# A change to a kernel

A Trainium2 kernel in Tile for eight cores. Each change is traced through the code before it is run; then its result is given, and at the end why.

## The inputs

From the reference program:

~~~python
kernel_name = 'mk_decoder_preln_d1_seqx_r8_fc4bb7'
~~~

The reference program's inputs, by name, type and shape, before any split over the cores:

~~~text
x: bfloat16 [32, 128, 128]
ctx_1024: bfloat16 [32, 77, 128]
L0_attn_Wq: bfloat16 [128, 128]
L0_attn_bq: bfloat16 [128]
L0_attn_Wk: bfloat16 [128, 128]
L0_attn_bk: bfloat16 [128]
L0_attn_Wv: bfloat16 [128, 128]
L0_attn_bv: bfloat16 [128]
L0_attn_Wo: bfloat16 [128, 128]
L0_attn_bo: bfloat16 [128]
L0_attn_m: bfloat16 [16]
L0_xattn_fm_w: bfloat16 [8, 8]
L0_xattn_fm_b: bfloat16 [8]
L0_xattn_fc_w: bfloat16 [128, 256]
L0_xattn_fc_b: bfloat16 [128]
L0_ffn_router_w: bfloat16 [16, 128]
L0_ffn_gate_up_proj: bfloat16 [16, 128, 256]
L0_ffn_down_proj: bfloat16 [16, 128, 128]
L0_ffn_shared_gate_w: bfloat16 [512, 128]
L0_ffn_shared_up_w: bfloat16 [512, 128]
L0_ffn_shared_down_w: bfloat16 [128, 512]
~~~

## The kernel

This version passes the check below.

~~~python
from contextlib import ExitStack
from concourse import mybir
import concourse.bass as bass
AF = mybir.ActivationFunctionType
ALU = mybir.AluOpType
DT = mybir.dt
AX = mybir.AxisListType
F32, F16, BF16 = DT.float32, DT.float16, DT.bfloat16
B, T, D, H, K = 4, 128, 128, 16, 77
SHIFT_LN2 = 6
SH = SHIFT_LN2 * 0.6931471805599453
SSCALE = 2.0 ** (2 * SHIFT_LN2) / 128.0 ** 0.5
OFFSET = 70.0
def input_shard_spec():
    ax = ("core_a", "core_b", "hbm")
    return {"x": (ax, None, None), "ctx_1024": (ax, None, None)}
def fv(ap, dims, off=0):
    return bass.AP(ap.tensor, ap.offset + off, [ap.ap[0]] + [list(d) for d in dims])
def kernel(tc, ins, outs):
    nc = tc.nc
    ins = {k: v[:] for k, v in ins.items()}
    x, ctxi = ins["x"], ins["ctx_1024"]
    V, S, P, G = nc.vector, nc.scalar, nc.tensor, nc.gpsimd
    out = outs[0][:]
    with tc.sbuf_pool(name="cst", bufs=1) as cp, tc.sbuf_pool(name="wk", bufs=1) as wp, \
            tc.psum_pool(name="ps", bufs=1) as ps, ExitStack() as late:
        early = ExitStack()
        px = early.enter_context(tc.psum_pool(name="px", bufs=1))
        pf = []
        def ct(shape, dt, name):
            return cp.tile(shape, dt, name=name)
        sfx = [""]
        kept = {}
        def kt_(shape, dt, name):
            if name not in kept:
                kept[name] = ct(shape, dt, name)
            return kept[name]
        def wt(shape, dt, name, bufs=2):
            return wp.tile(shape, dt, name=name + sfx[0], bufs=1 if sfx[0] else bufs)
        def pa(shape=(128, 512), dt=F32):
            return ps.tile(list(shape), dt, name="pa", bufs=2, tag="pa")
        def pp():
            return px.tile([128, 2, 512], F32, name="pp", bufs=2, tag="pp")
        def gt(shape=(128, 512), dt=F32):
            return pf[0].tile(list(shape), dt, name="gt", bufs=2, tag="gt")
        def sb(shape=(128, 512), dt=F32):
            return pf[0].tile(list(shape), dt, name="sb", bufs=2, tag="sb")
        def switch_psum():
            early.close()
            pf.append(late.enter_context(tc.psum_pool(name="pf", bufs=1)))
        pm = pa
        xt = [ct([128, 2, D], BF16, f"xt{h}") for h in range(2)]
        wqkv = ct([128, 3 * D], BF16, "wqkv")
        brow = ct([1, 3 * D], BF16, "brow")
        cx = ct([K, B, D], BF16, "cx")
        fmw = ct([8, 8], BF16, "fmw")
        fmb = ct([1, 8], BF16, "fmb")
        mrow = ct([1, H], BF16, "mrow")
        wo = ct([128, D], BF16, "wo")
        bo = ct([1, D], BF16, "bo")
        fcb = ct([1, D], BF16, "fcb")
        fcw = ct([128, 256], BF16, "fcw")
        rwt = ct([16, D], BF16, "rwt")
        sgw = ct([128, 4, D], BF16, "sgw")
        suw = ct([128, 4, D], BF16, "suw")
        sdw = ct([128, 4 * D], BF16, "sdw")
        wgu = ct([128, 16, 256], BF16, "wgu")
        wdn = ct([128, 16, 128], BF16, "wdn")
        dma = nc.sync.dma_start
        dma2 = nc.scalar.dma_start
        xr = x.rearrange("b t f -> t b f")
        dma(out=xt[0][:], in_=xr[:, 0:2, :])
        dma(out=brow[:, 0:D], in_=ins["L0_attn_bq"].unsqueeze(0))
        for i, n in enumerate(("q", "k", "v")):
            dma(out=wqkv[:, i * D:(i + 1) * D], in_=ins[f"L0_attn_W{n}"])
        dma(out=cx[:], in_=ctxi.rearrange("b t f -> t b f"))
        dma(out=wo[:], in_=ins["L0_attn_Wo"])
        dma(out=bo[:], in_=ins["L0_attn_bo"].unsqueeze(0))
        dma(out=fcb[:], in_=ins["L0_xattn_fc_b"].unsqueeze(0))
        dma(out=fcw[:], in_=ins["L0_xattn_fc_w"])
        dma(out=rwt[:], in_=ins["L0_ffn_router_w"])
        dma(out=sgw[:], in_=ins["L0_ffn_shared_gate_w"].rearrange("(c p) h -> p c h", p=128))
        dma(out=suw[:], in_=ins["L0_ffn_shared_up_w"].rearrange("(c p) h -> p c h", p=128))
        dma(out=sdw[:], in_=ins["L0_ffn_shared_down_w"])
        dma(out=wgu[:], in_=ins["L0_ffn_gate_up_proj"].rearrange("e h f -> h e f"))
        dma(out=wdn[:], in_=ins["L0_ffn_down_proj"].rearrange("e f h -> f e h"))
        ones32 = ct([128, 128], F32, "ones32")
        onesr = ct([1, 128], BF16, "onesr")
        nh = ct([128, 4], F32, "nh")
        offc = ct([128, 1], F32, "offc")
        LNN = 4.852030263919617
        nln = ct([1, 1], F32, "nln")
        warm = ct([128, 1], F32, "warm")
        identf = ct([128, 128], F32, "identf")
        idh = ct([128, 128], F16, "idh")
        idb = ct([128, 128], BF16, "idb")
        nex = ct([128, 4], F32, "nex")
        one = ct([128, 1], F32, "one")
        def consts():
            V.memset(nh[:], -0.5)
            V.memset(ones32[:], 1.0)
            V.memset(onesr[:], 1.0)
            V.memset(offc[:], OFFSET)
            V.memset(nln[:], -0.5 * LNN)
            G.affine_select(out=identf[:], in_=ones32[:], compare_op=ALU.is_equal, fill=0.0, base=0,
                            pattern=[[-1, 128]], channel_multiplier=1)
            for i, n in enumerate(("k", "v"), 1):
                G.dma_start(out=brow[:, i * D:(i + 1) * D], in_=ins[f"L0_attn_b{n}"].unsqueeze(0))
            dma2(out=xt[1][:], in_=xr[:, 2:4, :])
            dma2(out=fmw[:], in_=ins["L0_xattn_fm_w"])
            S.activation(warm[:], nh[:, 0:1], AF.Exp)
            dma2(out=fmb[:], in_=ins["L0_xattn_fm_b"].unsqueeze(0))
            dma2(out=mrow[:], in_=ins["L0_attn_m"].unsqueeze(0))
            V.tensor_copy(idh[:], identf[:])
            V.tensor_copy(idb[:], identf[:])
        hm8 = ct([128, H], F32, "hm8")
        par = ct([128, 2], F32, "par")
        par8 = ct([128, 2, 4], F32, "par8")
        io = ct([128, 16], F32, "io")
        mSH = ct([128, 1], F32, "mSH")
        vf = [ct([K, 2, H, 17], F16, f"vf{h}") for h in range(2)]
        wf = ct([128, H, 16], BF16, "wf")
        wf2 = wf[:].rearrange("p h e -> p (h e)")
        bcol = ct([128, 1], F32, "bcol")
        browf = ct([1, 16, 16], BF16, "browf")
        maskS = ct([128, H, 8], F32, "maskS")
        kf = [ct([128, B, K], F16, f"kf{g}") for g in range(2)]
        kblk = [ct([128, B, 2, K], F16, f"kb{g}") for g in range(2)]
        cxT = ct([128, B, K], BF16, "cxT")
        fcT = ct([128, 2, D], BF16, "fcT")
        rw = ct([128, 16], BF16, "rw")
        sgT, suT, sdT = [ct([128, 4, D], BF16, n) for n in ("sgT", "suT", "sdT")]
        def prep_pool():
            G.affine_select(out=hm8[:], in_=ones32[:, :H], compare_op=ALU.is_ge, fill=0.0, base=0,
                            pattern=[[-8, H]], channel_multiplier=1)
            G.affine_select(out=hm8[:], in_=hm8[:], compare_op=ALU.is_ge, fill=0.0, base=7,
                            pattern=[[8, H]], channel_multiplier=-1)
            for pr in range(2):
                G.affine_select(out=par8[:, pr, :], in_=ones32[:, :4], compare_op=ALU.is_ge, fill=0.0,
                                base=-16 * pr, pattern=[[-32, 4]], channel_multiplier=1)
                G.affine_select(out=par8[:, pr, :], in_=par8[:, pr, :], compare_op=ALU.is_ge, fill=0.0,
                                base=16 * pr + 15, pattern=[[32, 4]], channel_multiplier=-1)
            G.memset(mSH[:], -SH)
            G.memset(one[:], 1.0)
            G.iota(nex[:], pattern=[[4, 4]], base=-13, channel_multiplier=0, allow_small_or_imprecise_dtypes=True)
            G.iota(io[:], pattern=[[-1, 16]], base=16, channel_multiplier=0, allow_small_or_imprecise_dtypes=True)
        def prep_vf():
            for h in range(2):
                G.memset(vf[h][:].rearrange("p b h e -> p (b h e)"), 2.0 ** -SHIFT_LN2)
        def prep_par():
            V.tensor_reduce(par[:], par8[:], AX.X, ALU.add)
        scps = {}
        def sc_a():
            sm = ct([1, H], F32, "sm")
            S.activation(sm[:], mrow[:], AF.Tanh, scale=0.5)
            sm3 = ct([1, H], F32, "sm3")
            S.activation(sm3[:], sm[:], AF.Exp, scale=-0.5 * LNN, bias=nln[:])
            scps["sm3"] = sm3
        def sc_p():
            sm3 = scps["sm3"]
            scps[0] = pm()
            P.matmul(scps[0][:, :H], ones32[0:1, :], sm3[:], start=True, stop=True)
        def sc_b():
            hs8 = ct([128, H], F32, "hs8")
            V.tensor_tensor(hs8[:], scps[0][:, :H], hm8[:], ALU.mult)
            G.tensor_copy(maskS[:], fv(hs8[:], [(1, 16), (0, 8)]))
        fwT = ct([8, 16], BF16, "fwT")
        rep = ct([8, 128], BF16, "rep")
        brf = ct([1, 16], F32, "brf")
        def fm_t():
            fwp = scps["fw"] = pm((128, 1024), BF16)
            P.transpose(fwp[:8, :8], fmw[:], idb[:8, :8])
        def fm_a():
            fwp = scps["fw"]
            V.tensor_copy(fwT[:, 0:8], fwp[:8, :8])
            V.tensor_scalar(fwT[:, 8:16], fwp[:8, :8], -1.0, None, ALU.mult)
        def fm_g():
            G.tensor_copy(fv(rep[:], [(8, 16), (1, 8)]), fv(idb[:8, :8], [(0, 16), (1, 8)]))
            G.tensor_copy(brf[:, 0:8], fmb[:])
            G.tensor_scalar(brf[:, 8:16], fmb[:], -1.0, None, ALU.mult)
            G.tensor_copy(browf[:], fv(brf[:], [(0, 16), (1, 16)]))
        def fm_b():
            wfp = pm()
            P.matmul(wfp[:, :16], rep[:], fwT[:], start=True, stop=True, skip_group_check=True)
            P.matmul(wfp[:, 16:17], browf[:, 0:8, :].rearrange("p h e -> p (h e)"), onesr[:, 0:1], start=True, stop=True,
                     skip_group_check=True)
            V.tensor_scalar(bcol[:], wfp[:, 16:17], -SH, None, ALU.add)
            V.tensor_tensor(wf[:], fv(wfp[:], [(0, 16), (1, 16)]), fv(hm8[:], [(1, 16), (0, 16)]), ALU.mult)
        def prep_cxT():
            tp = pa((128, 1024), BF16)
            for b in range(B):
                P.transpose(tp[:, b * 78:b * 78 + 77], cx[:, b, :], idb[:K, :K])
            act_copy(cxT[:], fv(tp[:], [(78, 4), (1, 77)]))
        def prep_k(g):
            kp = pa()
            P.matmul(kp[:, :B * K], wf2[:, g * 128:(g + 1) * 128], cxT[:].rearrange("p b k -> p (b k)"),
                     start=True, stop=True)
            S.activation(kf[g][:].rearrange("p b k -> p (b k)"), kp[:, :B * K], AF.Exp, bias=bcol[:])
        def prep_kd(g):
            km = ct([128, B], F16, f"km{g}")
            V.tensor_reduce(km[:], kf[g][:], AX.X, ALU.max)
            kd = ct([128, B, K], F16, f"kd{g}")
            G.tensor_tensor(kd[:], kf[g][:], fv(km[:], [(1, B), (0, K)]), ALU.subtract)
            return kd
        def prep_kb(g, kd):
            for pr in range(2):
                V.tensor_scalar(kblk[g][:, :, pr, :], kd[:], par[:, pr:pr + 1], None, ALU.mult)
        def prep_v(b2):
            vp = pa()
            P.matmul(vp[:K, :], onesr[:, :K], fv(browf[:], [(0, 2), (1, 256)]), start=True, stop=False,
                     skip_group_check=True)
            for j in range(2):
                b = b2 * 2 + j
                P.matmul(vp[:K, j * 256:(j + 1) * 256], cxT[:, b, :], wf2, start=False, stop=(j == 1),
                         skip_group_check=True)
            S.activation(vf[b2][:, :, :, 0:16], vp[:K, :].rearrange("p (b h e) -> p b h e", b=2, h=16),
                         AF.Exp, bias=mSH[:K, :])
        def prep_fcT():
            tp = pa((128, 1024), BF16)
            for c in range(2):
                P.transpose(tp[:, c * 128:(c + 1) * 128], fcw[:, c * 128:(c + 1) * 128], idb[:])
            P.transpose(tp[:, 256:272], rwt[:], idb[:16, :16])
            S.activation(fcT[:].rearrange("p c f -> p (c f)"), tp[:, 0:256], AF.Copy)
            S.activation(rw[:], tp[:, 256:272], AF.Copy)
        def sw_t(k):
            src, dst, sc = ((sgw[:].rearrange("p c h -> p (c h)"), sgT, 1.0),
                            (suw[:].rearrange("p c h -> p (c h)"), suT, 1.0), (sdw[:], sdT, 1.0))[k]
            tp = sb((128, 1024), BF16) if k else pa((128, 1024), BF16)
            for c in range(4):
                P.transpose(tp[:, c * 128:(c + 1) * 128], src[:, c * 128:(c + 1) * 128], idb[:])
            return tp, dst
        def sw_c(k, td, ev=None):
            tp, dst = td
            (ev or act_copy)(dst[:].rearrange("p c f -> p (c f)"), tp[:, 0:512])
        def prep_sw(k, ev=None):
            sw_c(k, sw_t(k), ev)
        R = [ps.tile([128, 2, D], F32, name=f"R{h}", bufs=1)[:] for h in range(2)]
        def ln_bn(src, name):
            st = wt([128, 2, 6], F32, name + "st")
            for j in range(2):
                V.bn_stats(st[:, j, :], src[:, j, :])
            return st
        def ln_ag(st, name):
            mv = wt([128, 2, 2], F32, name + "mv")
            for j in range(2):
                V.bn_aggr(mv[:, j, :], st[:, j, :])
            return mv
        def ln_stats(src, name):
            st = wt([128, 2, 6], F32, name + "st")
            mv = wt([128, 2, 2], F32, name + "mv")
            for j in range(2):
                V.bn_stats(st[:, j, :], src[:, j, :])
            for j in range(2):
                V.bn_aggr(mv[:, j, :], st[:, j, :])
            return mv
        def rs_pool(mv, name):
            ve = wt([128, 2], F32, name + "lv")
            V.tensor_scalar(ve[:], mv[:, :, 1], 1e-5, None, ALU.add)
            rs = wt([128, 2], F32, name + "rs")
            G.tensor_tensor(rs[:], ve[:], nh[:, :2], ALU.pow)
            return rs
        def ln_norm(src, mv, rs, name):
            xn = wt([128, 2, D], F16, name + "xn")
            for j in range(2):
                V.tensor_scalar(xn[:, j, :], src[:, j, :], mv[:, j, 0:1], rs[:, j:j + 1], ALU.subtract, ALU.mult)
            return xn
        def tposed(src, name, eng=None, o=None, tp=None):
            tp = tp or pa((128, 1024), F16)
            for j in range(2):
                P.transpose(tp[:, j * 128:(j + 1) * 128], src[:, j, :], idh[:])
            if o is None:
                o = wt([128, 256], F16, name)
            (eng or S.copy)(o[:], tp[:, :256])
            return o
        def act_copy(o, i, scale=1.0):
            S.activation(o, i, AF.Copy, scale=scale)
        qks, qTs, mms = {}, {}, {}
        def qk_bias(h):
            qks[h] = pp()
            for j in range(2):
                P.matmul(qks[h][:, j, 0:384], onesr[:], brow[:], start=True, stop=False, skip_group_check=True)
        def at_norm(h):
            mv = ln_stats(xt[h], "l1")
            return mv, rs_pool(mv, "l1")
        def at_xn(h, st):
            return ln_norm(xt[h], st[0], st[1], "l1")
        def at_T(xn):
            return tposed(xn, "xnT", act_copy)
        n2s, vvs, qkhs = {}, {}, {}
        def at_qkv(h, xnT):
            qk = qks[h]
            for j in range(2):
                P.matmul(qk[:, j, 0:384], xnT[:, j * 128:(j + 1) * 128], wqkv[:], start=False, stop=True,
                         skip_group_check=True)
            sq = wt([128, 2, 256], F32, "sq")
            S.activation(sq[:], qk[:, :, 0:256], AF.Square)
            n2s[h] = sq
        n2, rns = {}, {}
        def at_n2(h):
            n2[h] = wt([128, 64], F32, f"n2{h}")
            V.tensor_reduce(n2[h][:], n2s[h][:].rearrange("p b (h d) -> p (b h) d", d=8), AX.X, ALU.add)
        def at_rn():
            n2c, yi, rn = {}, {}, rns
            for h in range(2):
                n2c[h] = wt([128, 64], F32, f"n2c{h}")
                V.tensor_scalar(n2c[h][:], n2[h][:], 1e-24, None, ALU.max)
            for h in range(2):
                yi[h] = wt([128, 64], DT.int32, f"yi{h}")
                V.tensor_scalar(yi[h][:], n2c[h][:].bitcast(DT.int32), -0.5, 1597463007.0, ALU.mult, ALU.add)
                rn[h] = yi[h][:].bitcast(F32)
            t1, t2 = {}, {}
            for st in range(2):
                for h in range(2):
                    t1[h] = wt([128, 64], F32, f"nt1{st}{h}")
                    V.scalar_tensor_tensor(t1[h][:], n2c[h][:], -0.5, rn[h], ALU.mult, ALU.mult)
                for h in range(2):
                    t2[h] = wt([128, 64], F32, f"nt2{st}{h}")
                    V.tensor_tensor(t2[h][:], t1[h][:], rn[h], ALU.mult)
                for h in range(2):
                    r2 = wt([128, 64], F32, f"nr{st}{h}")
                    V.scalar_tensor_tensor(r2[:], t2[h][:], 1.5, rn[h], ALU.add, ALU.mult)
                    rn[h] = r2[:]
        def at_hat(h, k):
            hat = qkhs[h, k] = wt([128, 2, D], F16, f"hat{k}")
            V.tensor_tensor(hat[:].rearrange("p b (h d) -> p b h d", d=8),
                            fv(qks[h][:], [(512, 2), (8, 16), (1, 8)], off=128 * k),
                            fv(rns[h], [(32, 2), (1, 16), (0, 8)], off=16 * k), ALU.mult)
        def at_vv(h):
            vv = wt([128, 2, D], F16, "vv")
            S.activation(vv[:], qks[h][:, :, 256:384], AF.Copy)
            vvs[h] = vv
        stps = {}
        def at_S(h):
            stp = stps[h] = pa()
            for j in range(2):
                P.matmul(stp[:, j * 128:(j + 1) * 128], vvs[h][:, j, :], qkhs[h, 1][:, j, :], start=True, stop=True)
        def at_stm(h):
            stm = wt([128, 2, D], F16, "stm")
            V.tensor_tensor(stm[:], stps[h][:, :256].rearrange("p (b f) -> p b f", b=2),
                            fv(maskS[:], [(0, 2), (1, 128)]), ALU.mult)
            return stm
        def at_qT(h):
            tp = pp()[:].rearrange("p b f -> p (b f)").bitcast(F16)
            qTs[h] = tposed(qkhs[h, 0], None, act_copy, ct([128, 256], F16, f"qT{h}"), tp)
        def at_M(h, stm):
            mp = pa()
            for j in range(2):
                P.matmul(mp[:, j * 128:(j + 1) * 128], stm[:, j, :], wo[:], start=True, stop=True)
            mms[h] = ct([128, 2, D], F16, f"mm{h}")
            S.activation(mms[h][:].rearrange("p b f -> p (b f)"), mp[:, :256], AF.Copy)
        def pairs(h, dst):
            return h == 0 and dst is R[0]
        def add_pairs(b, lhs, off, rhs, start, stop, paired=False):
            for j in range(2):
                ls = fv(lhs, [(1, 64)], off=off + 64 * j) if paired else fv(lhs, [(2, 64)], off=off + j)
                P.matmul(R[0][64 * b:64 * b + 64, j, :], ls, rhs, start=start and j == 0,
                         stop=stop, skip_group_check=True)
        def x_bo(dst, h):
            if pairs(h, dst):
                for b in range(2):
                    add_pairs(b, idb[:], 0, xt[h][:, b, :], start=True, stop=False)
            else:
                P.matmul(dst, idb[:], xt[h][:], start=True, stop=False, skip_group_check=True)
            P.matmul(dst, onesr[:], fv(bo[:], [(0, 2), (1, D)]), start=False, stop=False, skip_group_check=True)
        def attn_add(dst, h):
            for j in range(2):
                if pairs(h, dst):
                    add_pairs(j, qTs[h][:], j * 128, mms[h][:, j, :], start=False, stop=True)
                    continue
                P.matmul(dst[:, j, :], qTs[h][:, j * 128:(j + 1) * 128], mms[h][:, j, :], start=False, stop=True,
                         skip_group_check=True)
        def x_fcb(h):
            P.matmul(R[h], onesr[:], fv(fcb[:], [(0, 2), (1, D)]), start=False, stop=False, skip_group_check=True)
        qf = {}
        def ln2_a(h):
            mv = ln_stats(R[h], "l2")
            return mv, rs_pool(mv, "l2")
        qps = {}
        def ln2_n(h, x1n, ev=None, then=None):
            x1T = tposed(x1n, "x1T", ev or act_copy)
            if then:
                then()
            qp = qps[h] = pa()
            for g in range(2):
                P.matmul(qp[:, g * 256:(g + 1) * 256], wf2[:, g * 128:(g + 1) * 128], x1T[:], start=True, stop=True,
                         skip_group_check=True)
        def ln2_q(h):
            qf[h] = wt([128, 2, 256], F16, "qf")
            S.activation(qf[h][:].rearrange("p g t -> p (g t)"), qps[h][:], AF.Exp, bias=bcol[:])
        pts, ovs, ohs, dcs = {}, {}, {}, {}
        def scores(b, pi, kk, shift=None):
            def q(i, g):
                qg = qf[b // 2][32 * i:32 * i + 32, g, :]
                return fv(qg, [(128, 2), (1, 64)], off=64 * b) if b < 2 else qg[:, (b - 2) * 128:(b - 1) * 128]
            sc = pp()
            for s in range(4):
                g, pr = divmod(s, 2)
                for ii in range(2):
                    i = 2 * pi + ii
                    P.matmul(sc[:K, ii, s * 128:(s + 1) * 128], kk[g][32 * i:32 * i + 32, b, pr, :],
                             q(i, g), start=(s == 0), stop=(shift is None),
                             skip_group_check=True)
            if shift is not None:
                for s in range(4):
                    for ii in range(2):
                        P.matmul(sc[:K, ii, s * 128:(s + 1) * 128], fv(shift[:], [(0, K)], off=4 * (2 * pi + ii) + s),
                                 idh[:], start=False, stop=True, skip_group_check=True)
            pts[b, pi] = wt([K, 8, 128], BF16, "pt", 4)
            if shift is None:
                S.activation(pts[b, pi][:].rearrange("p s t -> p (s t)"), sc[:K, :, :].rearrange("p i c -> p (i c)"),
                             AF.Exp, scale=SSCALE, bias=offc[:K, :])
            else:
                S.activation(pts[b, pi][:].rearrange("p s t -> p (s t)"), sc[:K, :, :].rearrange("p i c -> p (i c)"),
                             AF.Exp, scale=SSCALE)
        def xpv(b, pi):
            if pi == 0:
                ovs[b] = gt() if b == 3 else pa()
            ov = ovs[b]
            for i in (2 * pi, 2 * pi + 1):
                for s in range(4):
                    h = 8 * (s // 2) + 2 * i + s % 2
                    P.matmul(ov[:, h * 17:(h + 1) * 17], pts[b, pi][:, 4 * (i % 2) + s, :], vf[b // 2][:, b % 2, h, :],
                             start=True, stop=True, skip_group_check=True)
        def xnorm(b, part=False, hooks=()):
            ov = ovs[b]
            if b % 2 == 0:
                dcs[b // 2] = wt([128, 2, 16], F32, "dc")
            dc = dcs[b // 2][:, b % 2, :]
            V.tensor_scalar(dc, fv(ov[:], [(17, 16)], off=16), 1e-36, None, ALU.max)
            for hk in hooks:
                hk()
            rc = wt([128, 16], F32, "rc")
            V.reciprocal(rc[:], dc)
            rcs[b] = rc
            if not part:
                xoh(b)
        rcs = {}
        def xoh(b):
            ov, rc = ovs[b], rcs[b]
            oh = wt([128, 16, 16], F16, "oh")
            V.tensor_tensor(oh[:], fv(ov[:], [(17, 16), (1, 16)]), fv(rc[:], [(1, 16), (0, 16)]), ALU.mult)
            ohs[b] = oh
        def xfc(b, ev=None):
            oh = ohs[b]
            ot = pa((128, 1024), F16)
            for g in range(2):
                P.transpose(ot[:, g * 128:(g + 1) * 128], oh[:, g * 8:(g + 1) * 8, :].rearrange("p h e -> p (h e)"),
                            idh[:])
            oT = wt([128, 256], F16, "oT")
            (ev or V.tensor_copy)(oT[:], ot[:, :256])
            oTs[b] = oT
        oTs = {}
        def xadd(b):
            oT = oTs[b]
            for g in range(2):
                if b < 2:
                    add_pairs(b, oT[:], g * 128, fcT[:, g, :], start=False, stop=True, paired=True)
                    continue
                P.matmul(R[b // 2][:, b % 2, :], oT[:, g * 128:(g + 1) * 128], fcT[:, g, :], start=False, stop=True,
                         skip_group_check=True)
        ck = []
        def check_m(h):
            if h == 0:
                ck.append(wt([128, 2], F32, "dm"))
            V.tensor_reduce(ck[0][:, h:h + 1], dcs[h][:].rearrange("p b e -> p (b e)"), AX.X, ALU.min)
        def check_i():
            dm = ck.pop()
            vi = wt([128, 2], F32, "vi")
            V.tensor_scalar(vi[:], dm[:], 1e-34, None, ALU.is_lt)
            ck.append(vi)
        def check_p():
            vi = ck.pop()
            cp_ = gt()
            ck.append(cp_)
            for h in range(2):
                P.matmul(cp_[:1, 0:1], vi[:, h:h + 1], ones32[:, 0:1], start=(h == 0), stop=(h == 1))
        def check_f():
            cp_ = ck.pop()
            fl = wt([1, 1], DT.int32, "fl")
            V.tensor_scalar(fl[:], cp_[:1, 0:1], 1.0, None, ALU.min)
            ck.append(fl)
        def redo(fl):
            cnt = nc.values_load(fl[0:1, 0:1], min_val=0, max_val=1)
            with tc.If(cnt > 0):
                sfx[0] = "_r"
                qa = wt([128, B, 2, 128], F16, "qa")
                va = wt([K, B, H * 17], F16, "va")
                oa = wt([128, B, 256], F16, "oa")
                for h in range(2):
                    for g in range(2):
                        for b in range(2):
                            src = qf[h][:, g, :]
                            src = fv(src, [(128, 2), (1, 64)], off=64 * b) if h == 0 else fv(src, [(64, 2), (1, 64)], off=128 * b)
                            V.tensor_copy(qa[:, 2 * h + b, g, :].rearrange("p (j t) -> p j t", j=2), src)
                    V.tensor_copy(va[:, 2 * h:2 * h + 2, :], vf[h][:].rearrange("p b h e -> p b (h e)"))
                    x_bo(R[h], h)
                    attn_add(R[h], h)
                    x_fcb(h)
                with tc.For_i(0, B) as b:
                    kt = [wt([128, 2, K], F16, f"kt{g}") for g in range(2)]
                    q = wt([128, 2, 128], F16, "qb")
                    v = wt([K, H * 17], F16, "vb")
                    V.tensor_copy(q[:], qa[:, bass.ds(b, 1), :, :].rearrange("p b g t -> p (b g) t"))
                    V.tensor_copy(v[:], va[:, bass.ds(b, 1), :].rearrange("p b e -> p (b e)"))
                    for g in range(2):
                        for pr in range(2):
                            V.tensor_scalar(kt[g][:, pr, :], kf[g][:, bass.ds(b, 1), :].rearrange("p b k -> p (b k)"),
                                            par[:, pr:pr + 1], None, ALU.mult)
                    negm = wt([128, 16], F16, "negm")
                    for i in range(4):
                        at = pa()
                        for g in range(2):
                            P.matmul(at[:, g * 154:(g + 1) * 154], q[32 * i:32 * i + 32, g, :],
                                     kt[g][32 * i:32 * i + 32, :, :].rearrange("p r k -> p (r k)"),
                                     start=True, stop=True, skip_group_check=True)
                        V.tensor_reduce(negm[:, 4 * i:4 * i + 4], at[:, :308].rearrange("p (s k) -> p s k", k=K),
                                        AX.X, ALU.max, negate=True)
                    ov = pa()
                    for pi in range(2):
                        sc = [gt(), gt()]
                        for s in range(4):
                            g, pr = divmod(s, 2)
                            for ii in range(2):
                                i = 2 * pi + ii
                                P.matmul(sc[ii][:K, s * 128:(s + 1) * 128], kt[g][32 * i:32 * i + 32, pr, :],
                                         q[32 * i:32 * i + 32, g, :], start=(s == 0), stop=False, skip_group_check=True)
                        for s in range(4):
                            for ii in range(2):
                                P.matmul(sc[ii][:K, s * 128:(s + 1) * 128],
                                         fv(negm[:], [(0, K)], off=4 * (2 * pi + ii) + s),
                                         idh[:], start=False, stop=True, skip_group_check=True)
                        pt = wt([K, 8, 128], BF16, "pt")
                        for ii in range(2):
                            S.activation(pt[:, 4 * ii:4 * ii + 4, :].rearrange("p s t -> p (s t)"), sc[ii][:K, :],
                                         AF.Exp, scale=SSCALE)
                        for k in range(8):
                            i, s = 2 * pi + k // 4, k % 4
                            h = 8 * (s // 2) + 2 * i + s % 2
                            P.matmul(ov[:, h * 17:(h + 1) * 17], pt[:, k, :], v[:, h * 17:(h + 1) * 17],
                                     start=True, stop=True, skip_group_check=True)
                    rc = wt([128, 16], F32, "rc")
                    V.reciprocal(rc[:], fv(ov[:], [(17, 16)], off=16))
                    oh = wt([128, 16, 16], F16, "oh")
                    V.tensor_tensor(oh[:], fv(ov[:], [(17, 16), (1, 16)]), fv(rc[:], [(1, 16), (0, 16)]), ALU.mult)
                    ot = pa((128, 1024), F16)
                    for g in range(2):
                        P.transpose(ot[:, g * 128:(g + 1) * 128],
                                    oh[:, g * 8:(g + 1) * 8, :].rearrange("p h e -> p (h e)"), idh[:])
                    V.tensor_copy(oa[:, bass.ds(b, 1), :].rearrange("p b e -> p (b e)"), ot[:, :256])
                for b in range(B):
                    for g in range(2):
                        if b < 2:
                            add_pairs(b, oa[:], b * 256 + g * 128, fcT[:, g, :], start=False, stop=True,
                                      paired=True)
                            continue
                        P.matmul(R[b // 2][:, b % 2, :], oa[:, b, g * 128:(g + 1) * 128], fcT[:, g, :], start=False,
                                 stop=True, skip_group_check=True)
                f_ln(0)
                f_n(0)
                f_T(0)
                f_lg(0)
                f_route(0)
                S.activation(warm[:], nh[:, 0:1], AF.Silu)
                sfx[0] = ""
        F = [{}, {}]
        def f_ln(h):
            mv = ln_stats(R[h], "l3")
            F[h]["st"] = (mv, rs_pool(mv, "l3"))
        def f_n(h):
            F[h]["hn"] = ln_norm(R[h], *F[h]["st"], "l3")
        def f_na(h):
            mv, rs = F[h]["st"]
            nm = wt([128, 2], F32, "l3nm")
            G.tensor_tensor(nm[:], F[h]["nm"][:], rs[:], ALU.mult)
            xn = F[h]["hn"] = wt([128, 2, D], F16, "l3xn")
            for j in range(2):
                S.activation(xn[:, j, :], R[h][:, j, :], AF.Identity, scale=rs[:, j:j + 1], bias=nm[:, j:j + 1])
        def f_T(h):
            F[h]["hT"] = tposed(F[h]["hn"], "hT", act_copy, kt_([128, 256], F16, f"hT{h}"),
                                gt((128, 1024), F16) if h == 0 else None)
        def f_lg(h):
            hT = F[h]["hT"]
            lg = sb() if h == 0 else pa()
            for j in range(2):
                P.matmul(lg[:, j * 16:(j + 1) * 16], hT[:, j * 128:(j + 1) * 128], rw[:], start=True, stop=True,
                         skip_group_check=True)
            F[h]["lg"] = lg
        def f_route(h, hooks=()):
            hooks = list(hooks)
            def hook():
                if hooks:
                    hooks.pop(0)()
            lgv = F[h]["lg"][:, :32].rearrange("p (b e) -> p b e", e=16)
            mx = wt([128, 2], F32, "mx")
            V.tensor_reduce(mx[:], lgv, AX.X, ALU.max)
            hook()
            th = wt([128, 2], F32, "th")
            S.activation(th[:], mx[:], AF.Tanh, scale=0.5)
            ei = wt([128, 2, 16], F32, "ei")
            for j in range(2):
                V.scalar_tensor_tensor(ei[:, j, :], lgv[:, j, :], mx[:, j:j + 1], io[:], ALU.is_equal, ALU.mult)
            hook()
            es, scr = kt_([128, 2], F16, f"es{h}"), kt_([128, 2], F16, f"scr{h}")
            V.tensor_scalar(scr[:], th[:], 0.5, 0.5, ALU.mult, ALU.add)
            V.tensor_reduce(es[:], ei[:], AX.X, ALU.max)
            hook()
            F[h]["es"], F[h]["scr"] = es, scr
        def f_bc(h):
            ep, sp = gt() if h == 0 else pa(), pa()
            for o, src in ((ep, F[h]["es"]), (sp, F[h]["scr"])):
                for j in range(2):
                    P.matmul(o[:, j * 128:(j + 1) * 128], fv(src[:], [(0, 128)], off=j), idh[:], start=True, stop=True,
                             skip_group_check=True)
            eb = kt_([128, 256], F16, f"eb{h}")
            S.activation(eb[:], ep[:, :256], AF.Copy)
            F[h]["eb"] = eb
            F[h]["sp"] = sp
            if "mk" not in F[h]:
                F[h]["mk"] = [(wt([128, 3, 256], F16, f"mk{q}"), wt([128, 256], F16, f"mp{q}")) for q in range(4)]
        def f_hs(h):
            hsT = F[h]["hsT"] = kt_([128, 256], F16, f"hsT{h}")
            V.tensor_tensor(hsT[:], F[h]["hT"][:], F[h]["sp"][:, :256], ALU.mult)
        def f_mp(h, q):
            m3, m1 = F[h]["mk"][q]
            eb = F[h]["eb"]
            sq = wt([128, 256], F16, "msq")
            S.activation(sq[:], eb[:], AF.Square, bias=nex[:, q:q + 1])
            S.activation(m1[:], sq[:], AF.Relu, scale=-1.0, bias=one[:])
        def f_mask(h, q, m1_too=True):
            m3, m1 = F[h]["mk"][q]
            eb = F[h]["eb"]
            if m1_too:
                V.tensor_scalar(m1[:], eb[:], float(13 - 4 * q), None, ALU.is_equal)
            for k in range(3):
                V.tensor_scalar(m3[:, k, :], eb[:], float(16 - 4 * q - k), None, ALU.is_equal)
        def masked(h, q, src, dt, name):
            m3, m1 = F[h]["mk"][q]
            x3, x1_ = wt([128, 3, 256], dt, name + "3", 4), wt([128, 256], dt, name + "1", 4)
            G.tensor_tensor(x1_[:], m1[:], src[:], ALU.mult)
            V.tensor_tensor(x3[:], m3[:], fv(src[:], [(0, 3), (1, 256)]), ALU.mult)
            return [x3[:, k, :] for k in range(3)] + [x1_[:]]
        def f_gu(h):
            F[h]["gu"] = [gt() for _ in range(h + 1)]
        def f_xm(h, q):
            F[h]["xe", q] = masked(h, q, F[h]["hsT"], F16, "xe")
        def f_xe(h, q, part=(0, 1, 2, 3)):
            xe, gu = F[h]["xe", q], F[h]["gu"]
            if h == 1:
                ks = [(k, t) for k in (0, 1, 2, 3) for t in range(2)] if q < 3 else [(k, t) for t in range(2) for k in range(4)]
                for k, t in ks:
                    e = 4 * q + k
                    for j in range(2):
                        P.matmul(gu[t][:, j * 128:(j + 1) * 128], wgu[:, e, j * 128:(j + 1) * 128],
                                 xe[k][:, t * 128:(t + 1) * 128], start=(e == 0 and j == 0), stop=(e == 15),
                                 skip_group_check=True)
                return
            gu = gu[0]
            for i in part:
                k = (3, 0, 1, 2)[i]
                e = 4 * q + k
                for j in range(2):
                    P.matmul(gu[:, j * 256:(j + 1) * 256], wgu[:, e, j * 128:(j + 1) * 128], xe[k],
                             start=(q == 0 and i == part[0] and j == 0), stop=(q == 3 and i == part[-1]), skip_group_check=True)
        def glu_act(g, u, shape, name):
            sl, uc = [wt(shape, BF16, name + t, 4) for t in "su"]
            S.activation(sl[:], g, AF.Silu)
            S.activation(uc[:], u, AF.Copy)
            return sl, uc
        def glu_mul(su, shape, name, eng):
            hh = wt(shape, BF16, name + "h", 8)
            eng.tensor_tensor(hh[:], su[0][:], su[1][:], ALU.mult)
            return hh
        def f_shgu(h, c, bank=None):
            hT = F[h]["hT"]
            if ("sg", c) not in F[h]:
                F[h]["sg", c] = (bank or sb)()
            sg = F[h]["sg", c]
            for j, w in ((0, sgT), (1, suT)):
                P.matmul(sg[:, j * 256:(j + 1) * 256], w[:, c, :], hT[:], start=True, stop=True,
                         skip_group_check=True)
        def f_sha(h, c):
            sg = F[h]["sg", c]
            F[h]["sa", c] = glu_act(sg[:, 0:256], sg[:, 256:512], [128, 256], "sh")
        def f_shm(h, c, eng):
            F[h]["sh", c] = glu_mul(F[h]["sa", c], [128, 256], "sh", eng)
        def f_shd(h, c):
            hh = F[h]["sh", c]
            for j in range(2):
                P.matmul(R[h][:, j, :], hh[:, j * 128:(j + 1) * 128], sdT[:, c, :], start=False,
                         stop=False, skip_group_check=True)
        def f_ga(h):
            gu = F[h]["gu"][0]
            F[h]["ga"] = glu_act(gu[:, 0:256], gu[:, 256:512], [128, 256], "rh")
        def f_gm(h):
            F[h]["rh"] = glu_mul(F[h]["ga"], [128, 256], "rh", V)
        def f_hm(h, q):
            F[h]["he", q] = masked(h, q, F[h]["rh"], BF16, "he")
        def f_he(h, q):
            he = F[h]["he", q]
            for k in range(4):
                e = 4 * q + k
                for j in range(2):
                    P.matmul(R[h][:, j, :], he[k][:, j * 128:(j + 1) * 128], wdn[:, e, :], start=False,
                             stop=(e == 15), skip_group_check=True)
        last = {}
        def f_split():
            last["r"] = wt([128, D], F32, "rres", 1)
            S.activation(last["r"][:], R[1][:, 1, :], AF.Copy)
            last["acc"] = sb()
        def f_shd1(c, j):
            o = R[1][:, 0, :] if j == 0 else last["acc"][:, :D]
            P.matmul(o, F[1]["sh", c][:, j * 128:(j + 1) * 128], sdT[:, c, :], start=(j == 1 and c == 0), stop=False,
                     skip_group_check=True)
        def f_glu1(j):
            gu = F[1]["gu"][j]
            sl, rh = wt([128, 128], BF16, "rs1"), wt([128, 128], BF16, "rh1")
            S.activation(sl[:], gu[:, 0:128], AF.Silu)
            V.tensor_tensor(rh[:], gu[:, 128:256], sl[:], ALU.mult)
            F[1]["rh", j] = rh
        def f_hm1(q, j):
            m3, m1 = F[1]["mk"][q]
            rh = F[1]["rh", j]
            x3, x1_ = wt([128, 3, 128], BF16, "hx3", 8), wt([128, 128], BF16, "hx1", 8)
            cols = slice(j * 128, (j + 1) * 128)
            (G if q < 3 - 2 * j else V).tensor_tensor(x1_[:], m1[:, cols], rh[:], ALU.mult)
            V.tensor_tensor(x3[:], m3[:, :, cols], fv(rh[:], [(0, 3), (1, 128)]), ALU.mult)
            F[1]["hx", q, j] = [x3[:, k, :] for k in range(3)] + [x1_[:]]
        def f_he1(q, j):
            o = R[1][:, 0, :] if j == 0 else last["acc"][:, :D]
            for k, he in enumerate(F[1]["hx", q, j]):
                e = 4 * q + k
                P.matmul(o, he, wdn[:, e, :], start=False, stop=(e == 15), skip_group_check=True)
        def gather(y, name, nb):
            every = ct([128, 8, nb, D], BF16, name)
            with tc.collective(replica_groups=[list(range(8))], shared_outs=[every[:]], sems=1) as cc:
                (recv,) = cc.sems
                cc.remote_dma_broadcast_einops(every[:].rearrange("p r b f -> p r (b f)"),
                                               y[:].rearrange("p b f -> p (b f)"), remote_sem=recv,
                                               repeat="R p f -> S p R f")
                cc.wait_inc(recv, 16, acquire=[every[:]])
            return every
        ov_ = out.rearrange("(r b) t f -> t r b f", r=8)
        def f_y0():
            last["y"] = wt([128, 2, D], BF16, "y")
            S.activation(last["y"][:], R[0], AF.Copy)
        def f_out0():
            every = gather(last["y"], "every0", 2)
            nc.sync.dma_start(out=out.rearrange("(r n b) (q j) f -> n (b q) r (j f)", r=8, n=2, j=2)[0],
                              in_=every[:].rearrange("p r j f -> p r (j f)"))
        def f_y1(j):
            y = last["y", j] = wt([128, 1, D], BF16, f"y1{j}")
            if j == 0:
                S.activation(y[:, 0, :], R[1][:, 0, :], AF.Copy)
            else:
                V.tensor_tensor(y[:, 0, :], last["acc"][:, :D], last["r"][:], ALU.add)
        def f_out1(j):
            every = gather(last["y", j], f"every1{j}", 1)
            nc.sync.dma_start(out=ov_[:, :, 2 + j, :], in_=every[:, :, 0, :])
        ET = mybir.EngineType
        with tc.manual_schedule(engines={ET.PE, ET.Activation, ET.DVE, ET.Pool}):
            consts()
            prep_pool()
            s0 = at_norm(0)
            s1 = at_norm(1)
            prep_par()
            qk_bias(0)
            xn0 = at_xn(0, s0)
            qk_bias(1)
            T0 = at_T(xn0)
            fm_g()
            prep_vf()
            xn1 = at_xn(1, s1)
            T1 = at_T(xn1)
            fm_t()
            at_qkv(0, T0)
            fm_a()
            fm_b()
            at_qkv(1, T1)
            at_n2(0)
            at_n2(1)
            prep_cxT()
            x_bo(R[0], 0)
            sc_a()
            prep_k(0)
            prep_k(1)
            at_vv(0)
            at_vv(1)
            prep_v(0)
            sc_p()
            x_bo(R[1], 1)
            at_rn()
            sc_b()
            at_hat(0, 1)
            at_S(0)
            at_hat(1, 1)
            at_S(1)
            st0 = at_stm(0)
            at_M(0, st0)
            at_hat(0, 0)
            at_qT(0)
            st1 = at_stm(1)
            at_M(1, st1)
            at_hat(1, 0)
            attn_add(R[0], 0)
            at_qT(1)
            attn_add(R[1], 1)
            kd0 = prep_kd(0)
            m0 = ln2_a(0)
            prep_sw(0)
            prep_v(1)
            kd1 = prep_kd(1)
            b1 = ln_bn(R[1], "l2")
            x10 = ln_norm(R[0], *m0, "l2")
            mv1 = ln_ag(b1, "l2")
            m1 = (mv1, rs_pool(mv1, "l2"))
            prep_kb(0, kd0)
            ln2_n(0, x10, None, prep_fcT)
            ln2_q(0)
            prep_kb(1, kd1)
            x11 = ln_norm(R[1], *m1, "l2")
            x_fcb(0)
            scores(0, 0, kblk)
            scores(0, 1, kblk)
            ln2_n(1, x11, V.tensor_copy)
            scores(1, 0, kblk)
            xpv(0, 0)
            ln2_q(1)
            scores(1, 1, kblk)
            xpv(0, 1)
            xnorm(0)
            scores(2, 0, kblk)
            xpv(1, 0)
            xfc(0)
            xpv(1, 1)
            scores(2, 1, kblk)
            xnorm(1)
            scores(3, 0, kblk)
            xfc(1)
            xadd(0)
            xadd(1)
            scores(3, 1, kblk)
            xpv(2, 0)
            x_fcb(1)
            xpv(2, 1)
            f_ln(0)
            S.activation(warm[:], nh[:, 0:1], AF.Silu)
            switch_psum()
            xpv(3, 0)
            xpv(3, 1)
            xnorm(2, True)
            f_n(0)
            f_T(0)
            xnorm(3, True, [lambda: check_m(0), lambda: check_m(1)])
            check_i()
            xoh(3)
            prep_sw(1)
            f_lg(0)
            check_p()
            xoh(2)
            xfc(3, act_copy)
            f_route(0, [check_f])
            tsd = sw_t(2)
            xfc(2, act_copy)
            sw_c(2, tsd)
            xadd(3)
            f_shgu(0, 0)
            xadd(2)
        redo(ck.pop())
        with tc.manual_schedule(engines={ET.PE, ET.Activation, ET.DVE, ET.Pool}):
            S.activation(warm[:], nh[:, 0:1], AF.Silu)
            b3 = ln_bn(R[1], "l3")
            f_bc(0)
            f_shgu(0, 1)
            f_hs(0)
            f_mask(0, 0)
            f_xm(0, 0)
            mv3 = ln_ag(b3, "l3")
            F[1]["nm"] = wt([128, 2], F32, "l3n")
            F[1]["st"] = (mv3, rs_pool(mv3, "l3"))
            V.tensor_scalar(F[1]["nm"][:], mv3[:, :, 0], -1.0, None, ALU.mult)
            f_sha(0, 0)
            f_sha(0, 1)
            f_shgu(0, 2, gt)
            f_shgu(0, 3, pa)
            f_sha(0, 2)
            f_sha(0, 3)
            f_na(1)
            f_mask(0, 1)
            f_xm(0, 1)
            f_gu(0)
            f_xe(0, 0, (1, 2, 3, 0))
            f_T(1)
            f_xe(0, 1, (1, 2, 3, 0))
            f_mask(0, 2)
            f_xm(0, 2)
            f_lg(1)
            f_mask(0, 3)
            f_shgu(1, 0)
            f_xe(0, 2, (1, 2, 3, 0))
            f_xm(0, 3)
            f_route(1)
            f_sha(1, 0)
            f_bc(1)
            f_xe(0, 3, (1, 2, 3, 0))
            f_ga(0)
            for c in range(3):
                f_shm(0, c, G)
            f_hs(1)
            f_mask(1, 0)
            f_xm(1, 0)
            f_gm(0)
            f_hm(0, 0)
            f_shgu(1, 1)
            f_shd(0, 0)
            f_shd(0, 1)
            f_hm(0, 1)
            f_shm(0, 3, V)
            f_sha(1, 1)
            f_gu(1)
            f_xe(1, 0)
            f_shd(0, 2)
            f_he(0, 0)
            f_shd(0, 3)
            f_he(0, 1)
            f_mp(1, 2)
            f_mp(1, 3)
            f_hm(0, 2)
            f_he(0, 2)
            f_hm(0, 3)
            f_he(0, 3)
            f_mask(1, 1)
            f_xm(1, 1)
            f_y0()
            f_shgu(1, 2)
            f_sha(1, 2)
            f_xe(1, 1)
            f_shgu(1, 3)
            f_sha(1, 3)
            f_mask(1, 2, False)
            f_xm(1, 2)
            f_mask(1, 3, False)
            f_xm(1, 3)
            f_out0()
            f_xe(1, 2)
            f_shm(1, 0, G)
            f_shm(1, 1, G)
            f_shm(1, 2, V)
            f_shm(1, 3, V)
            f_split()
            f_xe(1, 3)
            f_glu1(0)
            f_hm1(0, 0)
            f_hm1(1, 0)
            f_glu1(1)
            f_hm1(2, 0)
            f_hm1(3, 0)
            for c in range(4):
                f_shd1(c, 0)
                f_shd1(c, 1)
            for q in range(4):
                f_he1(q, 0)
            f_y1(0)
            f_hm1(0, 1)
            f_he1(0, 1)
            f_out1(0)
            for q in range(1, 4):
                f_hm1(q, 1)
                f_he1(q, 1)
            f_y1(1)
            f_out1(1)
~~~

## The check

Each version is built for the chip and then run in the instruction-level simulator with its race detector on. The run must end, and the outputs must be finite and agree with the reference within bounds. A version can fail by a data race, a semaphore race, a deadlock, NaN or inf, wrong values, a read of memory that it has not written, or a refusal by the build. The simulator fills memory that was never written with NaN and refuses most reads of bytes that still belong to an earlier tile. Tile gives a tile its slot at its first write; tiles of one tag take their slots in the order in which the code first writes them, while other ready work may be reordered; a deadlock over slots is found when the kernel is built.

## Change 1, to the kernel above

~~~diff
--- before.py
+++ after.py
@@ -560,6 +560,7 @@
                 f_T(0)
                 f_lg(0)
                 f_route(0)
+                f_bc(0)
                 S.activation(warm[:], nh[:, 0:1], AF.Silu)
                 sfx[0] = ""
         F = [{}, {}]
@@ -580,7 +581,7 @@
                                 gt((128, 1024), F16) if h == 0 else None)
         def f_lg(h):
             hT = F[h]["hT"]
-            lg = sb() if h == 0 else pa()
+            lg = pa() if h else gt() if sfx[0] else sb()
             for j in range(2):
                 P.matmul(lg[:, j * 16:(j + 1) * 16], hT[:, j * 128:(j + 1) * 128], rw[:], start=True, stop=True,
                          skip_group_check=True)
@@ -606,20 +607,21 @@
             hook()
             F[h]["es"], F[h]["scr"] = es, scr
         def f_bc(h):
-            ep, sp = gt() if h == 0 else pa(), pa()
-            for o, src in ((ep, F[h]["es"]), (sp, F[h]["scr"])):
+            if "bc" not in F[h]:
+                F[h]["bc"] = sb() if h == 0 else pa()
+            o = F[h]["bc"]
+            for i, src in enumerate((F[h]["es"], F[h]["scr"])):
                 for j in range(2):
-                    P.matmul(o[:, j * 128:(j + 1) * 128], fv(src[:], [(0, 128)], off=j), idh[:], start=True, stop=True,
-                             skip_group_check=True)
-            eb = kt_([128, 256], F16, f"eb{h}")
-            S.activation(eb[:], ep[:, :256], AF.Copy)
-            F[h]["eb"] = eb
-            F[h]["sp"] = sp
+                    P.matmul(o[:, (2 * i + j) * 128:(2 * i + j + 1) * 128], fv(src[:], [(0, 128)], off=j), idh[:],
+                             start=(i == 0 and j == 0), stop=True, skip_group_check=True)
+        def f_eb(h, ev):
+            eb = F[h]["eb"] = kt_([128, 256], F16, f"eb{h}")
+            ev(eb[:], F[h]["bc"][:, 0:256])
             if "mk" not in F[h]:
                 F[h]["mk"] = [(wt([128, 3, 256], F16, f"mk{q}"), wt([128, 256], F16, f"mp{q}")) for q in range(4)]
         def f_hs(h):
             hsT = F[h]["hsT"] = kt_([128, 256], F16, f"hsT{h}")
-            V.tensor_tensor(hsT[:], F[h]["hT"][:], F[h]["sp"][:, :256], ALU.mult)
+            V.tensor_tensor(hsT[:], F[h]["hT"][:], F[h]["bc"][:, 256:512], ALU.mult)
         def f_mp(h, q):
             m3, m1 = F[h]["mk"][q]
             eb = F[h]["eb"]
@@ -859,31 +861,32 @@
             xoh(2)
             xfc(3, act_copy)
             f_route(0, [check_f])
+            xfc(2, act_copy)
             tsd = sw_t(2)
-            xfc(2, act_copy)
-            sw_c(2, tsd)
             xadd(3)
-            f_shgu(0, 0)
+            f_bc(0)
             xadd(2)
         redo(ck.pop())
         with tc.manual_schedule(engines={ET.PE, ET.Activation, ET.DVE, ET.Pool}):
             S.activation(warm[:], nh[:, 0:1], AF.Silu)
             b3 = ln_bn(R[1], "l3")
-            f_bc(0)
-            f_shgu(0, 1)
             f_hs(0)
+            f_eb(0, V.tensor_copy)
             f_mask(0, 0)
-            f_xm(0, 0)
             mv3 = ln_ag(b3, "l3")
             F[1]["nm"] = wt([128, 2], F32, "l3n")
             F[1]["st"] = (mv3, rs_pool(mv3, "l3"))
+            f_xm(0, 0)
             V.tensor_scalar(F[1]["nm"][:], mv3[:, :, 0], -1.0, None, ALU.mult)
+            f_shgu(0, 2, gt)
+            f_shgu(0, 3, pa)
+            sw_c(2, tsd)
+            f_shgu(0, 0)
+            f_shgu(0, 1)
+            f_sha(0, 2)
+            f_sha(0, 3)
             f_sha(0, 0)
             f_sha(0, 1)
-            f_shgu(0, 2, gt)
-            f_shgu(0, 3, pa)
-            f_sha(0, 2)
-            f_sha(0, 3)
             f_na(1)
             f_mask(0, 1)
             f_xm(0, 1)
@@ -901,6 +904,7 @@
             f_route(1)
             f_sha(1, 0)
             f_bc(1)
+            f_eb(1, act_copy)
             f_xe(0, 3, (1, 2, 3, 0))
             f_ga(0)
             for c in range(3):
~~~

### Trace

Step 1. The hunks in order.
- `redo` gains `f_bc(0)` after `f_route(0)`, inside the `If`; it touches the PSUM tile `F[0]["bc"]`.
- `f_lg`: the logits tile is `pa` for h=1, `gt` in the redo, `sb` otherwise.
- `f_bc`: one cached bank `bc` (`sb` for h=0, `pa` for h=1) holds es in columns 0-255 and scr in 256-511; only the first of four matmuls has start.
- `f_eb` is new: it evacuates columns 0-255 to `eb` with a given engine and creates `mk`.
- `f_hs` reads `bc[:, 256:512]`.
- End of block one: `xfc(2)` goes before `sw_t(2)`; `sw_c(2)` and `f_shgu(0, 0)` leave; `f_bc(0)` enters.
- Block two: `f_eb(0, V.tensor_copy)` enters, `f_xm(0, 0)` moves after the layer-norm statistics, the shared gate/up order becomes 2, 3, copy of tsd, 0, 1.
- `f_eb(1, act_copy)` follows `f_bc(1)`.

Step 2. Do the four matmuls of `f_bc` give the right bank? The column starts are (2i+j)*128 = 0, 128, 256, 384; the last ends at 512, the bank's width in fp32. The first has start=True over 128 partitions. The Trainium skill's PSUM page says that this clears the bits of the whole bank in the quadrants written, and that a matmul without it overwrites where the bit is clear. Columns 128-511 are therefore overwritten, each once. With start on every matmul nothing would differ, since no column accumulates. In the redo the first matmul clears the bits again, so the second round replaces old sums and adds nothing. The values hold.

Step 3. Is `bc` present in the redo under that name? `f_bc(0)` in block one runs in Python before `redo(ck.pop())`, so `"bc" not in F[h]` is false there and the same tile is rewritten. `es` and `scr` come from `kt_`, so they are the same tiles in both paths, and the later `f_hs(0)` and `f_eb(0, ...)` read a tile that both paths have filled. Rewriting `es` on Vector in the redo must follow the PE reads of the first `f_bc(0)`; that is a tracked write after read on a tile.

Step 4. The `sb` tag has two slots. First writes in order: `prep_sw(1)` (#1), `f_lg(0)` (#2), `sw_t(2)` (#3), `f_bc(0)` (#4), then the redo, then `f_shgu(0, 0)` (#5), `f_shgu(0, 1)` (#6).
- #3 needs #1, whose copy `sw_c` on ScalarE was emitted inside `prep_sw(1)`.
- #4 needs #2, last read by `f_route`'s `scalar_tensor_tensor`; `f_bc(0)` waits for es from that chain anyway.
- During the redo #3 and #4 are both live, so a third `sb` tile there would never get a slot. Does the redo ask for one? Its only candidate was `f_lg`, and `gt() if sfx[0]` covers it because `sfx[0] = "_r"` until the end of the block. `f_T(0)` uses `gt`; the others use `gt` or `pa`.
- #5 needs tsd or bc freed: bc after `f_hs(0)` and `f_eb(0, V.tensor_copy)`, tsd after `sw_c(2, tsd)` on ScalarE, whose only earlier block-two neighbour is the Silu warm. Neither waits on `f_shgu(0, 0)`.

Step 5. The `gt` tag has two slots. Before the redo: `ovs[3]`, the `f_T(0)` tile, `cp_`; their last readers `xoh(3)`, the copy and `check_f` all sit in block one. In the loop each pi takes two score tiles, freed by two Exps. Afterwards come `f_T(0)` and `f_lg(0)`, freed by the copy and `f_route`. Then `f_shgu(0, 2, gt)`, `f_gu(0)`, and two tiles of `f_gu(1)`, the latter after `f_sha(0, 2)` and `f_ga(0)` earlier on ScalarE. No tile waits on a later one.

Step 6. The `pa` tag: `ovs[2]`, `xfc(3)`, `xfc(2)`, then after the redo `f_shgu(0, 3, pa)`, `f_T(1)`, `f_lg(1)`, `f_bc(1)`. `xfc(2)` needs `xoh(2)`, which precedes `f_route` on Vector; `f_lg(1)` needs `f_sha(0, 3)`, which precedes `f_na(1)` on ScalarE; `f_bc(1)` needs the `f_T(1)` copy. All run earlier on their engines.

Step 7. The order 2, 3, 0, 1 of `f_sha` changes who holds the four `shs`/`shu` slots. `f_sha(1, 0)` is the fifth and may need the tile of chunk 2, freed only by the third `f_shm(0, c, G)`, which stands after it in the code. Can Pool reach that multiply while ScalarE stalls? Pool's earlier work is `f_xm(0, 3)`, fed by Vector's `f_mask(0, 3)` and `hsT`; the three multiplies need only `f_sha(0, 0..2)`, already issued before. The `shh` tag has eight slots. Vector's `f_route(1)` needs the Tanh, which precedes `f_sha(1, 0)`. Nothing feeds back. `f_sha(1, 1)` may need chunk 3, freed by `f_shm(0, 3, V)`: Vector there waits on `f_eb(1, act_copy)` and `f_ga(0)`, both ahead of `f_sha(1, 1)` on ScalarE. No cycle in either case, whichever slot policy applies.

Step 8. For h=1, ScalarE reads `bc[:, 0:256]` and Vector reads `bc[:, 256:512]` of one bank. The Trainium skill's PSUM page says that two engines reading one bank and quadrant collide, even on disjoint columns. Formerly ep and sp were separate tiles. Is the pair ordered? Nothing in the data does so: `f_hs(1)` does not use `eb`. Both are accesses to one tile, and Tile's bank tracker serialises any same-bank pair of two engines within a tensor, so `f_hs(1)` waits for `f_eb(1, act_copy)`. ScalarE gets there after `f_sha(1, 0)`, which by step 7 waits on Pool only. For h=0 both readers are Vector.

Step 9. Operands. `V.tensor_copy(eb, bc[:, 0:256])` reads fp32 PSUM into F16 SBUF; `f_hs` has one PSUM input and one SBUF input. `mk` is created in `f_eb`, and `f_mask(0, 0)` and `f_mask(1, 0)` follow it. `f_mp` reads `eb` later still. Pool touches no PSUM.

Step 10. Does postponing `sw_c(2, tsd)` leave `sdT` unwritten at a reader? Its first reader is `f_shd(0, 0)`, far below the copy, and the redo reads no `sdT`. Moving `f_shgu(0, 0)` below the redo makes it read the final `hT0`, and `sgT`/`suT` were written in block one. `f_xm(0, 0)` now follows `rs_pool` on Pool; the pow needs only Vector's `ve`, issued before.

Step 11. `xfc(2)` before `sw_t(2)`: PE transposes `ohs[2]`, ready from `xoh(2)`; `oT` is the fourth tile of two slots and `xadd(0)`, `xadd(1)` have released the earlier ones. `xadd(3)` and `xadd(2)` read `oTs` as before.

Step 12. Weighing. No fault was found. The riskiest new access is the shared bank read by ScalarE and Vector for h=1, closed by same-tile bank ordering on `F[h]["bc"]`. The next is the `sb` pair held over the redo, closed by `lg = pa() if h else gt() if sfx[0] else sb()`. The forecast is that this version passes.

Verdict before the run: it passes the check (chance of passing: 89 in 100).

### Result

The version passed the check.

## Why change 1 passed

A near version deadlocked:

~~~text
concourse.bass_interp.DeadlockException: Deadlock detected!
Tile sb_916 (needed by I-752, BassTileConditionalBlock from kernel.py::484) is waiting for a slot of tag 'sb' (without tag= or offset=, a tile's tag is its name) of pool 'pf' (bufs=2); all of that tag's slots are held by sb_723, sb_730.
If the tiles on a line above must be live at the same time, raise bufs= for their tag or give some of them another tag.
Core 0, ins I-935, InstActivation from kernel.py::871 deadlocked waiting for instruction I-932, InstActivation from kernel.py::564 to complete in instruction I-935
[cut]
~~~

From that version to this one:

~~~diff
--- before.py
+++ after.py
@@ -582,5 +582,5 @@
         def f_lg(h):
             hT = F[h]["hT"]
-            lg = sb() if h == 0 else pa()
+            lg = pa() if h else gt() if sfx[0] else sb()
             for j in range(2):
                 P.matmul(lg[:, j * 16:(j + 1) * 16], hT[:, j * 128:(j + 1) * 128], rw[:], start=True, stop=True,
~~~

The riskiest place is the `sb` tag, which has `bufs=2`. At the `If`, two `sb` tiles are live across it. One is tsd, from `tsd = sw_t(2)`, whose copy `sw_c(2, tsd)` now stands in the second block. The other is `F[0]["bc"]`, taken by the early `f_bc(0)` and read after the join by `f_hs(0)` and `f_eb(0, V.tensor_copy)`.

The redo calls `f_lg(0)` again. With `lg = sb() if h == 0 else pa()` that call asks for a third `sb` tile inside the conditional. The near version's message shows this: `sb_916`, needed by the `BassTileConditionalBlock`, waits while `sb_723` and `sb_730` hold all the slots. By the code these two are tsd and bc, the only earlier `sb` tiles whose last readers come after the block, so neither can be released first.

The passing version differs only in `lg = pa() if h else gt() if sfx[0] else sb()`. `sfx[0]` is `"_r"` during that call, so the logits go to `gt`, whose two slots are free by then. The added `f_bc(0)` in the redo takes no slot, because `if "bc" not in F[h]` is false there.

The rule, from the message: tiles of one tag live at the same time cannot exceed its `bufs`. Finding the deadlock while building gives no program.

On a chip. No chip run of this version is shown, and a pass in the simulator leaves that open.

The trace in hindsight. Step 4 decided it: it counted tsd and bc as live across the redo, said a third `sb` tile there "would never get a slot", and closed the doubt with the `sfx[0]` line. The near version's message confirms that count.

One clause is false. Step 8 says that `f_sha(1, 0)` "by step 7 waits on Pool only". It also reads the bank that PE fills in `f_shgu(1, 0)`, so it waits on PE too. That call stands earlier in the code and needs only `hT1`, the shared weights and an `sb` slot freed by `f_sha(0, 0)` or `f_sha(0, 1)`, so no cycle follows and the conclusion of step 8 stands. Step 11 holds: `xadd(0)` and `xadd(1)` free both `oT` slots, and `xfc(3)` and `xfc(2)` take one each.

The pass settles the slot doubts of steps 4 to 7. The order in step 8 rests on Tile serialising same-bank accesses by two engines within one tile.

To carry over. When a tile's last reader moves past a Tile `If`, count the tiles of its tag live across the block and every tile of that tag that the block itself requests, against `bufs`.
